# A change to a kernel

A Trainium2 kernel in raw Bass. Each change is traced through the code before it is run; then its result is given, and at the end why.

## The inputs

From the reference program:

~~~python
kernel_name = 'mk_adaln_d1_jaxref_r8_d6f58e'
~~~

The reference program's inputs, by name, type and shape:

~~~text
L0_attn_x: float32 [4, 512, 128]
L0_attn_w_qkv: float32 [384, 128]
L0_attn_b_qkv: float32 [384]
L0_attn_w_out: float32 [128, 128]
L0_attn_b_out: float32 [128]
L0_attn_q_gamma: float32 [16, 8]
L0_attn_k_gamma: float32 [16, 8]
L0_ffn_w_gate: float32 [352, 128]
L0_ffn_w_up: float32 [352, 128]
L0_ffn_w_down: float32 [128, 352]
L0_c: float32 [4, 128]
L0_wmod: float32 [128, 768]
~~~

## The kernel

This version passes the check below. Parts that the changes do not touch are left out, as marked.

~~~python
from contextlib import ExitStack
import numpy as np
import concourse.bass as bass
from concourse import mybir
F32 = mybir.dt.float32
BF16 = mybir.dt.bfloat16
I32 = mybir.dt.int32
ALU = mybir.AluOpType
ACT = mybir.ActivationFunctionType
AX = mybir.AxisListType
P = 128
QB = 16
LN_EPS = 1e-5
# ... lines 14 to 20 left out
LN1_STATS, LN1_RSTD, LN1_APPLY, X_TURN, X_MODULATE = 0, 1, 2, 3, 4
PROJECT = (5, 13)
# ... lines 23 to 33 stand in the diff
W_SCALE, W_ROUND, W_TURN, W_COPY = (25, 27, 29), (26, 28, 30), (8, 10, 12), (9, 11, 13)
def rope_tables(length, heads, dim):
    half = dim // 2
    inv = (1.0 / ROPE_THETA ** (np.arange(half, dtype=np.float32) / half)).astype(np.float32)
# ... lines 38 to 43 left out
def adaln_block(nc, x_in, w_qkv, b_qkv, w_out, b_out, q_gamma, k_gamma, w_gate, w_up, w_down, c_in, w_mod, out):
    B, L, C = x_in.shape
    H, D = q_gamma.shape
    I = w_gate.shape[0]
    T = L // P
    G = H // 4
    U = G * T
    NI = (I + P - 1) // P
    IH = I // 2
    IL = I - (NI - 1) * P
    NX, NH = C // QB, I // QB
    SLOTS = 6
    K_ROWS = 96
    STACK_LOADS = 2 * 3
    MAX_ROW = SLOTS * D
    CONSTS = 7
    SCALE = 1.0 / float(np.sqrt(np.float32(D)))
    assert C == P and H * D == P and L == 512 and I % (2 * QB) == 0
    ctx = ExitStack()
    with ctx:
        def sb(name, shape, dt=F32):
            return ctx.enter_context(nc.sbuf_tensor(name, shape, dt))
        def psum(name, shape, dt=F32):
            return ctx.enter_context(nc.psum_tensor(name, shape, dt))
        def sem(name):
            return ctx.enter_context(nc.semaphore(name))
# ... lines 70 to 80 left out
        parts_dram = nc.dram_tensor("parts_scratch", (2, 3, D, H, L), BF16, kind="Internal").ap()
        x_sb = sb("x_sb", [P, B, T, C])
# ... lines 83 to 102 left out
        modb = sb("modb", [P, B, 4, C])
# ... lines 104 to 109 left out
        mv = sb("mv", [P, 2, T, 2])
        lnv = sb("lnv", [P, 2, T])
        rstd = sb("rstd", [P, 2, T])
# ... lines 113 to 121 left out
        q_stack = sb("q_stack", [K_ROWS, 2, H, L], BF16)
        k_stack = sb("k_stack", [K_ROWS, 2, H, L], BF16)
        v_sb = sb("v_sb", [P, 2, T * H, 32])
        probs = sb("probs", [P, 4, 2, L])
        oT = sb("oT", [P, L])
        den = sb("den", [P, T * 4])
        o_tok = sb("o_tok", [P, T, C])
        xr = sb("xr", [P, 2, T, C])
        attn_out = sb("attn_out", [P, T, C])
        o_cT = attn_out[:, :, :].rearrange("p t c -> p (t c)")
        x2 = sb("x2", [P, 2, T, C])
        mod_t1, mod_t2 = x2[:, 0], x2[:, 1]
        WQ = T * C
        n2 = sb("n2", [P, T, C])
        h2 = n2[:, :, :].rearrange("p t c -> p (t c)")
        amax = sb("amax", [P, WQ // QB])
# ... lines 138 to 143 left out
        xq = h2
        xqT = sb("xqT", [P, L])
# ... lines 146 to 153 left out
        hq = sb("hq", [P, NI * P])
        hqT = sb("hqT", [P, NI, P])
        ffn_out = sb("ffn_out", [P, C])
        sc = psum("scores", [P, 2, 2, L])
        ps_o = psum("ps_o", [P, L])
        ps_p = psum("ps_p", [P, L])
        ps_t = psum("ps_t", [P, L])
# ... lines 161 to 177 left out
        s_ln2_stats, s_ln2_rstd = sem("ln2_stats_ready"), sem("ln2_rstd_ready")
# ... lines 179 to 182 left out
        s_t_full, s_t_free = sem("tail_bank_full"), sem("tail_bank_free")
# ... lines 184 to 193 left out
        s_pv = sem("pv_done")
        s_ot = sem("o_copied")
        s_xr = sem("residual_base_ready")
        s_x2 = sem("x2_ready")
        s_h2 = sem("h2_ready")
        s_qa = sem("quant_scaled")
        s_qb = sem("quant_rounded")
        s_sig_e, s_sig_c, s_sig = sem("sigmoid_exp_done"), sem("sigmoid_capped"), sem("sigmoid_done")
        s_hid = sem("hidden_ready")
        s_mx_full, s_mx_free = sem("max_scores_full"), sem("max_scores_free")
        s_mx_step = sem("max_split_step")
        s_mx_turned, s_mx_parts, s_mx_stored = sem("max_turned"), sem("max_parts_ready"), sem("max_rows_stored")
        s_y = sem("y_ready")
        s_out = [sem(f"output_stored_{i}") for i in range(2)]
        P0, T0, F0 = 2, B, 3
        XT_USE, Q_USE, QSS_USE, K_USE, KSS_USE, V_USE = range(6)
        FIRST_ORDER = (XT_USE, Q_USE, K_USE, V_USE, QSS_USE, KSS_USE)
        def parts_done(p, s, i=2):
            return 3 * (2 * p + s) + i + 1
# ... lines 213 to 216 left out
        def p_bank(p, i):
            if p == 0 and i in (K_USE, KSS_USE):
                return ps_o
            return ps_f if p == 0 and i == V_USE else ps_p
        def project_at(p, s):
# ... lines 222 to 266 stand in the diff
            return 3 + q_order[key]
        block = ctx.enter_context(nc.Block())
        @block.sync
        def _(sp):
            sp.dma_start(x_sb[:, 0], x_in[0].rearrange("(t p) c -> p t c", p=P)).then_inc(s_x[0], 16)
            sp.dma_start(ident[:, :], ident_dram).then_inc(s_w, 16)
            sp.dma_start(w_rows[:, 0:3, :], w_qkv.rearrange("(i p) c -> p i c", p=C)).then_inc(s_w, 16)
            sp.dma_start(w_rows[:, 3, :], w_out).then_inc(s_w, 16)
            sp.dma_start(cT[:, :], c_in.rearrange("b c -> c b"), allow_slow_non_contiguous=True).then_inc(s_small, 16)
            sp.dma_start(wmod, w_mod).then_inc(s_small, 16)
# ... lines 277 to 300 left out
            def store_parts(p, s):
# ... lines 302 to 312 left out
                src = parts_dram[s].rearrange("a d h n -> a d (h n)")
                for first, count, q_part in ((0, 3, 0), (3, 2, 1), (5, 1, 2)):
                    rows = stack[first * D:(first + count) * D, par].rearrange("r h n -> r (h n)")
                    if s:
                        sp.dma_start(rows, src[0:count].rearrange("a d m -> (a d) m")).then_inc(s_stack[par], 16)
                    else:
                        same = src[q_part].unsqueeze(0).broadcast_to([count, D, H * L])
                        sp.dma_start(rows, same).then_inc(s_stack[par], 16)
            def max_rows(b):
                sp.wait_ge(s_mx_parts, b + 1)
                for i in range(3):
                    row = q_stack[MAX_ROW + i:MAX_ROW + i + 1, b % 2].rearrange("o h (t n) -> o (h t) n", t=T)
                    sp.dma_start(row, max_parts[:, i, :]).then_inc(s_mx_stored, 16)
            def store_out(f, t):
                sp.wait_ge(s_y, T * f + t + 1)
                sp.dma_start(out[f, t * P:(t + 1) * P, :], x2[:, f % 2, t, :]).then_inc(s_out[f % 2], 16)
            for b in range(-1, B + 2):
                if b == 0:
                    sp.wait_ge(s_flag, 1)
                    unsafe = sp.value_load(flag[0:1, 0:1], min_val=0, max_val=1)
                if 0 <= b < B:
                    with sp.If(unsafe > 0):
                        max_rows(b)
                for tick in range(2 * U):
                    for s in range(2):
                        if b + 1 < B and tick == project_at(b + 1, s) + PARTS:
# ... lines 339 to 348 stand in the diff
        def _(pe):
            def bank(full, free, use):
                if use:
                    pe.wait_ge(free, use)
# ... lines 353 to 366 left out
            def ffn_weights(i):
                pe.wait_ge(s_qb, i + 1)
                bank(s_f_full, s_f_free, i)
                for n in range(NI):
                    at = (i * NI + n) * P
# ... lines 372 to 394 left out
            def values(p):
                if p:
                    pe.wait_ge(s_rms_read, 2 * p + 2)
                for t in range(T):
                    ins = pe.matmul(p_bank(p, V_USE)[:, t * P:(t + 1) * P], hT[:, t * P:(t + 1) * P], w_T[:, 2, :],
# ... lines 400 to 414 stand in the diff
                if b:
                    pe.wait_ge(s_exp, 2 * U * b)
                for h in range(H):
                    if H * b + h:
                        pe.wait_ge(s_mx_free, H * b + h)
                    for t in range(T):
                        ins = pe.matmul(sc[:, t // 2, t % 2, :], q_stack[0:MAX_ROW, b % 2, h, t * P:(t + 1) * P],
                                        k_stack[0:MAX_ROW, b % 2, h, :], start=True, stop=True)
                    ins.then_inc(s_mx_full, 1)
                pe.wait_ge(s_mx_free, H * (b + 1))
# ... lines 425 to 465 stand in the diff
                psum_bank, _, free, _, need = ffn_bank(f, key, t)
                if need:
# ... lines 468 to 475 stand in the diff
            def hq_turn(f, t):
                pe.wait_ge(s_qb, quant(f, t) + 1)
                out_bank = ffn_use(f, "h", t)
                for n in range(NI):
                    ins = pe.transpose(out_bank[:, n * P:(n + 1) * P], hq[:, n * P:(n + 1) * P], ident[:, :])
                ins.then_inc(s_f_full, 1)
            def down(f, t):
                pe.wait_ge(s_f_free, ffn_bank(f, "h", t)[3] + 1)
                out_bank = ffn_use(f, "d", t)
                for n in range(NI):
                    ins = pe.matmul(out_bank[:, 0:C], hqT[:, n, :], wd_T[:, n, :], start=(n == 0), stop=(n == NI - 1))
                ins.then_inc(s_f_full, 1)
            for b in range(-1, B + 2):
# ... lines 489 to 496 left out
                for tick in range(2 * U):
                    u, second = divmod(tick, 2)
                    if 0 <= b < B:
                        if not second and u + 1 < U:
                            scores(b, u + 1, 0)
# ... lines 502 to 510 stand in the diff
                        for s in range(2):
                            if tick == project_at(b + 1, s):
# ... lines 513 to 516 left out
                            values(b + 1)
                    if b == 0 and tick in MOD_ROWS:
# ... lines 519 to 541 stand in the diff
            def link(ins):
                nonlocal steps
                steps += 1
                ins.then_inc(s_act, 1)
                act.wait_ge(s_act, steps)
            act.preload_act_table_set("natural_log_exp_and_others")
            act.wait_ge(s_small, 32)
            act.activation(sil_e[:, :], cT[:, :], ACT.Exp, scale=-1.0).then_inc(s_sil_e, 1)
# ... lines 550 to 560 stand in the diff
                               scale=1.0 / D).then_inc(s_rms_read, 1)
                act.wait_ge(s_rms_read, 2 * p + s + 1)
                act.activation(rms_inv[:, s, :], rms_inv[:, s, :], ACT.Exp, scale=-0.5).then_inc(s_rms, 1)
            def softmax_exp(b, u, j):
                n = 2 * (U * b + u) + j
                act.wait_ge(s_sc, n + 1)
                if n >= 4:
                    act.wait_ge(s_pv, n // 2 - 1)
                act.activation(probs[:, n % 4], sc[:, j], ACT.Exp).then_inc(s_exp, 1)
            def copy_gate_up(f, t, half):
                psum_bank, full, free, n, _ = ffn_bank(f, f"g{half}", t)
                act.wait_ge(full, n + 1)
                if T * f + t >= 2 and half == 0:
                    act.wait_ge(s_hid, T * f + t - 1)
                act.activation(gu[:, t % 2, :, half * IH:(half + 1) * IH],
                               psum_bank[:, 0:2 * IH].rearrange("p (a n) -> p a n", a=2), ACT.Copy).then_inc(free, 1)
                if half:
                    act.wait_ge(free, n + 1)
                    act.activation(sig[:, t % 2], gu[:, t % 2, 0, :], ACT.Exp, scale=-1.0).then_inc(s_sig_e, 1)
            def sigmoid(f, t):
                act.wait_ge(s_sig_c, T * f + t + 1)
                link(act.activation(sig[:, t % 2], sig[:, t % 2], ACT.Ln, bias=1.0))
                act.activation(sig[:, t % 2], sig[:, t % 2], ACT.Exp, scale=-1.0).then_inc(s_sig, 1)
            for b in range(-1, B + 2):
                for n in range(2) if 0 <= b < B else ():
                    softmax_exp(b, 0, n)
                for tick in range(2 * U):
                    if 0 <= b < B and tick + 2 < 2 * U:
                        softmax_exp(b, tick // 2 + 1, tick % 2)
                    if b + 1 < B:
                        if tick == LN1_RSTD:
                            norm_rstd(0, b + 1)
                        for s in range(2):
                            if tick == project_at(b + 1, s) + RMS:
# ... lines 595 to 609 stand in the diff
            def link(ins):
                nonlocal steps
                steps += 1
                ins.then_inc(s_dve, 1)
                dve.wait_ge(s_dve, steps)
            dve.memset(q_stack[:, 0].rearrange("p h n -> p (h n)").bitcast(F32), 0.0).then_inc(s_q0, 1)
# ... lines 616 to 630 left out
            dve.tensor_copy(w_T[:, :, :].rearrange("p i c -> p (i c)"), ps_p[:, :]).then_inc(s_w_T, 1)
            dve.wait_ge(s_p_full, 2)
            dve.tensor_copy(shift_a[:, :], ps_p[:, 0:B])
            dve.tensor_scalar(scale_a[:, :], ps_p[:, B:2 * B], 1.0, None, ALU.add).then_inc(s_mod_a, 1)
            dve.wait_ge(s_mod_a, 1)
            def score_bound():
                dve.wait_ge(s_const, 16 * CONSTS)
                link(dve.tensor_tensor(gam_rows[0:1, 0, :], gam_rows[0:1, 0, :], gam_rows[0:1, 1, :], ALU.mult))
                link(dve.tensor_reduce(bound[0:1, 0:1], gam_rows[0:1, 0, :], AX.X, ALU.max, apply_absolute_value=True))
# ... lines 640 to 650 stand in the diff
                dve.wait_ge(s_ln1_rstd, p + 1)
                for t in range(T):
                    ins = dve.tensor_scalar(xn[:, t, :], x_sb[:, p, t, :], mv[:, 0, t, 0:1], rstd[:, 0, t:t + 1],
                                            ALU.subtract, ALU.mult)
                ins.then_inc(s_xn, 1)
            def x_modulate(p):
                dve.wait_ge(s_p_full, p_use(p, XT_USE) + 1)
                dve.tensor_scalar(hT[:, :], ps_p[:, :], scale_a[:, p:p + 1], shift_a[:, p:p + 1],
                                  ALU.mult, ALU.add).then_inc(s_hT, 1)
# ... lines 660 to 672 left out
            def normalise(p, s):
# ... lines 674 to 684 left out
                ins = dve.tensor_tensor(rest[:, :], normed, parts[:, s, 0, :], ALU.subtract)
# ... lines 686 to 693 left out
            def values(p):
# ... lines 695 to 701 left out
                for t in range(T):
                    ins = dve.tensor_tensor(v_sb[:, p % 2, t * H:(t + 1) * H, 0:D],
# ... lines 704 to 720 left out
            def quant_scale(src, blocks, count):
                slot = count % 2
                if count >= 2:
                    dve.wait_ge(s_qb, count - 1)
                n = blocks * QB
                s3 = src.rearrange("p (b k) -> p b k", k=QB)
                wide = lambda a: a.unsqueeze(2).broadcast_to([P, blocks, QB])
                link(dve.tensor_reduce(amax[:, 0:blocks], s3, AX.X, ALU.max, apply_absolute_value=True))
                dve.tensor_scalar(bscale[:, slot, 0:blocks], amax[:, 0:blocks], 1.0 / 6.0, 1e-12, ALU.mult, ALU.max)
                link(dve.tensor_scalar(bshrunk[:, 0:blocks], amax[:, 0:blocks], TIE_DOWN / 6.0, 1e-12 * TIE_DOWN,
                                       ALU.mult, ALU.max))
                link(dve.reciprocal(brecip[:, 0:blocks], bshrunk[:, 0:blocks]))
                link(dve.tensor_tensor(qn[:, slot, 0:n].rearrange("p (b k) -> p b k", k=QB), s3,
                                       wide(brecip[:, 0:blocks]), ALU.mult))
                link(dve.tensor_scalar(qm[:, slot, 0:n].bitcast(I32), qn[:, slot, 0:n].bitcast(I32), EXP_MASK, None,
                                       ALU.bitwise_and))
                dve.tensor_scalar(qm[:, slot, 0:n], qm[:, slot, 0:n], 1.0, HALF_STEP, ALU.max, ALU.mult).then_inc(s_qa, 1)
# ... lines 738 to 748 left out
            def row_maxima(b):
# ... lines 750 to 756 left out
                dve.tensor_copy(max_turned[:, :], sc[0:H * T, 0, 0, 0:P]).then_inc(s_mx_step, 1)
# ... lines 758 to 763 left out
                dve.tensor_copy(max_parts[:, 1, :], max_rest[:, :]).then_inc(s_mx_step, 1)
# ... lines 765 to 804 stand in the diff
            def hidden(f, t):
                dve.wait_ge(s_sig, T * f + t + 1)
                link(dve.tensor_tensor(hid[:, :], gu[:, t % 2, 0, :], sig[:, t % 2], ALU.mult))
                dve.tensor_tensor(hid[:, :], gu[:, t % 2, 1, :], hid[:, :], ALU.mult).then_inc(s_hid, 1)
                dve.wait_ge(s_hid, T * f + t + 1)
                quant_scale(hid[:, :], NH, quant(f, t))
            def copy_hq(f, t):
                psum_bank, full, free, n, _ = ffn_bank(f, "h", t)
                dve.wait_ge(full, n + 1)
                dve.tensor_copy(hqT[:, :, :].rearrange("p n c -> p (n c)"), psum_bank[:, 0:NI * P]).then_inc(free, 1)
            def gate_out(f, t):
                psum_bank, full, free, n, _ = ffn_bank(f, "d", t)
                dve.wait_ge(full, n + 1)
                if T * f + t:
                    dve.wait_ge(s_y, T * f + t)
                dve.tensor_tensor(ffn_out[:, :], psum_bank[:, 0:C], modb[:, f, 3, :], ALU.mult).then_inc(free, 1)
            for b in range(-1, B + 2):
# ... lines 822 to 824 left out
                if 0 <= b < B:
# ... lines 826 to 851 stand in the diff
                            x_modulate(p)
# ... lines 853 to 863 left out
                    if b == 0 and tick in W_SCALE:
# ... lines 865 to 891 stand in the diff
            def link(ins):
                nonlocal steps
                steps += 1
                ins.then_inc(s_pool, 1)
                pool.wait_ge(s_pool, steps)
# ... lines 897 to 916 left out
            def square(p, s):
# ... lines 918 to 920 left out
                pool.tensor_tensor(rot_sq[:, s, :], rot[:, s, :], rot[:, s, :], ALU.mult).then_inc(s_sq, 1)
# ... lines 922 to 926 left out
            def residual_base(p):
                if p == 0:
                    pool.wait_ge(s_mod, 1)
# ... lines 930 to 940 stand in the diff
                    pool.wait_ge(s_qb, count)
                pool.wait_ge(s_qa, count + 1)
                link(pool.tensor_tensor(qr[:, 0:n], qn[:, slot, 0:n], qm[:, slot, 0:n], ALU.add))
                link(pool.tensor_tensor(qr[:, 0:n], qr[:, 0:n], qm[:, slot, 0:n], ALU.subtract))
                pool.tensor_tensor(dst.rearrange("p (b k) -> p b k", k=QB), qr[:, 0:n].rearrange("p (b k) -> p b k", k=QB),
                                   bscale[:, slot, 0:blocks].unsqueeze(2).broadcast_to([P, blocks, QB]),
                                   ALU.mult).then_inc(s_qb, 1)
            def add_residual(f, t):
                _, _, free, n, _ = ffn_bank(f, "d", t)
                pool.wait_ge(free, n + 1)
# ... lines 951 to 969 stand in the diff
                                square(b + 1, s)
# ... lines 971 to 999 left out
~~~

## The check

Each version is built for the chip and then run in the instruction-level simulator with its race detector on. The run must end, and the outputs must be finite and agree with the reference within bounds. A version can fail by a data race, a semaphore race, a deadlock, NaN or inf, wrong values, a read of memory that it has not written, or a refusal by the build. The simulator fills memory that was never written with NaN and refuses most reads of bytes that still belong to an earlier tile. The race detector takes semaphore waits and drains, with what follows from them, as order. Queue order serves between TensorE's matmuls and transposes, except in the row-tile case below; on another engine it does not order a compute instruction's write after an earlier compute instruction's read, whatever the distance. It also counts as data races, when nothing orders them, two engines on one PSUM bank and 32-partition quadrant, reads included; two matmuls from different row tiles of one tiling mode into one bank and quadrant; and two Pool instructions in which different Q7 cores both read or both write the same 16 partitions, the cores being counted from each operand's start partition. A wait on an engine's compute instruction covers its earlier compute instructions. Most reads of SBUF or PSUM bytes last written under another tensor's name are refused, padding included.

## Change 1, to the kernel above

~~~diff
--- before.py
+++ after.py
@@ -23,11 +23,12 @@
 FIRST_PROJECT = (5, 6)
 TERMS, SQUARE, SUM_SQUARES, RMS, NORMALISE, SPLIT, PARTS = 1, 2, 5, 6, 7, 9, 10
 VALUES, FIRST_VALUES, BOUND = 21, 7, 9
-TAIL_COPY, TAIL_TURN, TAIL_DIVIDE = 0, 1, 2
-CHANNELS_TURN, CHANNELS_COPY, PROJECT_OUT, GATE_A, RESIDUAL = 3, 4, 5, 6, 7
-LN2_STATS, LN2_RSTD, LN2_APPLY = 8, 9, 10
-XQ_SCALE, XQ_ROUND, XQ_TURN, XQ_COPY = 13, 15, 19, 20
-TILE_FIRST, TILE_PITCH, LATE_PITCH = 21, 8, 4
+COPY, TURN, DIVIDE, C_TURN, C_COPY, PROJECT_OUT, GATE_A, RESIDUAL = range(8)
+LN2_STATS, LN2_RSTD, LN2_APPLY, XQ_SCALE, XQ_ROUND, XQ_TURN, XQ_COPY, FIRST, PITCH = range(8, 17)
+WHOLE = (0, 1, 2, 3, 4, 5, 6, 7, 8, 9, 10, 13, 15, 20, 20, 22, 8)
+BEFORE_LAST = (0, 1, 2, 3, 4, 5, 6, 7, 8, 9, 10, 13, 15, 19, 20, 21, 4)
+HALF_1 = (0, 1, 2, 3, 4, 5, 6, 7, 8, 9, 10, 11, 12, 15, 16, 17, 4)
+HALF_2 = (0, 1, 2, 3, 4, 5, 6, 7, 8, 9, 10, 11, 12, 15, 16, 17, 4)
 GATE_UP, GU_COPY, CAP, SIGMOID, HIDDEN, ROUND = (0, 2), (1, 3), 4, 5, 6, 8
 H_TURN, H_COPY, DOWN, GATE_B, ADD, STORE = 12, 13, 14, 15, 16, 17
 MOD_ROWS, CLEAR_SECOND, MOD_FINISH, BASE_0 = (1, 3, 5, 7), 8, 11, 16
@@ -222,45 +223,53 @@
             return (PROJECT if p else FIRST_PROJECT)[s]
         def values_at(p):
             return VALUES if p else FIRST_VALUES
-        def tile_at(f, t):
-            return TILE_FIRST + (TILE_PITCH if f < B - 2 else LATE_PITCH) * t
-        def following(b, tick):
-            return [(f, 2 * U * (b - 1 - f) + tick) for f in (b - 2, b - 1) if 0 <= f < B]
+        jobs = [(b, 0, T) for b in range(B - 1)] + [(B - 1, 0, T // 2), (B - 1, T // 2, T // 2)]
+        J = len(jobs)
+        stages = [WHOLE] * (B - 2) + [BEFORE_LAST, HALF_1, HALF_2]
+        def units_done(j, g):
+            b, t0, nt = jobs[j]
+            return U * b + G * t0 + nt * (g + 1)
+        def groups_due(b, tick, stage):
+            return [(j, g) for j in range(J) for g in range(G)
+                    if 2 * U * b + tick - 2 * units_done(j, g) == stages[j][stage]]
+        def jobs_due(b, tick, stage):
+            return [j for j in range(J) if 2 * U * b + tick - 2 * units_done(j, G - 1) == stages[j][stage]]
+        def tiles_due(b, tick, after):
+            return [(f, t0 + i) for j, (f, t0, nt) in enumerate(jobs) for i in range(nt)
+                    if 2 * U * b + tick - 2 * units_done(j, G - 1) == stages[j][FIRST] + stages[j][PITCH] * i + after]
         t_order, f_order, g_order, q_order = {}, {}, {}, {}
         for b in range(B + 2):
             for tick in range(2 * U):
-                for g in range(G - 1):
-                    if b < B and tick == 2 * T * (g + 1) + TAIL_TURN:
-                        t_order[b, "g", g] = len(t_order)
-                for f, r in following(b, tick):
-                    for key, at in (((f, "g", G - 1), TAIL_TURN), ((f, "c"), CHANNELS_TURN), ((f, "p"), PROJECT_OUT),
-                                    ((f, "x"), XQ_TURN)):
-                        if r == at:
-                            t_order[key] = len(t_order)
-                    if r == XQ_SCALE:
-                        q_order[f, "x"] = len(q_order)
-                    for t in range(T):
-                        for key, at in (("g0", GATE_UP[0]), ("g1", GATE_UP[1]), ("h", H_TURN), ("d", DOWN)):
-                            if r == tile_at(f, t) + at:
-                                order = g_order if key[0] == "g" and f >= B - 2 else f_order
-                                order[f, key, t] = len(order)
-                        if r == tile_at(f, t) + HIDDEN:
-                            q_order[f, t] = len(q_order)
+                for j, g in groups_due(b, tick, TURN):
+                    t_order[j, "g", g] = len(t_order)
+                for key, stage in (("c", C_TURN), ("p", PROJECT_OUT), ("x", XQ_TURN)):
+                    for j in jobs_due(b, tick, stage):
+                        t_order[j, key] = len(t_order)
+                for j in jobs_due(b, tick, XQ_SCALE):
+                    q_order[j, "x"] = len(q_order)
+                for key, after in (("g0", GATE_UP[0]), ("g1", GATE_UP[1]), ("h", H_TURN), ("d", DOWN)):
+                    for f, t in tiles_due(b, tick, after):
+                        order = g_order if key[0] == "g" and f >= B - 2 else f_order
+                        order[f, key, t] = len(order)
+                for f, t in tiles_due(b, tick, HIDDEN):
+                    q_order[f, t] = len(q_order)
         def ffn_bank(f, key, t):
             gate = key[0] == "g" and f >= B - 2
             order, base = (g_order, 0) if gate else (f_order, F0)
             full, free = (s_g_full, s_g_free) if gate else (s_f_full, s_f_free)
             late = (sc[:, 0, 0], sc[:, 0, 1], sc[:, 1, 0], sc[:, 1, 1]) if gate else (ps_f[:, :], ps_o[:, :], ps_t[:, :])
-            def bank_of(f, k):
-                if f == B - 1:
+            def bank_of(f, t, k):
+                if f == B - 1 and t >= T // 2:
                     return k % len(late)
                 return len(late) if gate else 0
             n = order[f, key, t]
-            mine = bank_of(f, n)
-            before = [i for (g, _, _), i in order.items() if i < n and bank_of(g, i) == mine]
+            mine = bank_of(f, t, n)
+            before = [i for (g, _, u), i in order.items() if i < n and bank_of(g, u, i) == mine]
             need = base + 1 + max(before) if before else base
-            bank = ps_p[:, :] if gate and f < B - 1 else late[mine]
+            bank = ps_p[:, :] if mine == 4 else late[mine]
             return bank, full, free, base + n, need
+        def job_of(f, t):
+            return max(j for j in range(J) if jobs[j][0] == f and jobs[j][1] <= t)
         def t_use(*key):
             return T0 + t_order[key]
         def quant(*key):
@@ -339,10 +348,8 @@
                             store_parts(b + 1, s)
                     if b == 0 and tick == CLEAR_SECOND + 1:
                         load_ffn_weights()
-                    for f, r in following(b, tick):
-                        for t in range(T):
-                            if r == tile_at(f, t) + STORE:
-                                store_out(f, t)
+                    for f, t in tiles_due(b, tick, STORE):
+                        store_out(f, t)
             for i in range(2):
                 sp.wait_ge(s_out[i], 16 * T * ((B - i + 1) // 2))
         @block.tensor
@@ -400,15 +407,24 @@
                                     start=True, stop=True)
                 ins.then_inc(s_p_full, 1)
             def scores(b, u, j):
-                g, kt, n = u // T, u % T, 2 * (U * b + u) + j
+                n = 2 * (U * b + u) + j
                 if u == 0 and j == 0:
                     pe.wait_ge(s_stack[b % 2], 16 * STACK_LOADS * (b // 2 + 1))
                 if n >= 2:
                     pe.wait_ge(s_exp, n - 1)
-                for i in range(2):
-                    h = 4 * g + 2 * j + i
-                    ins = pe.matmul(sc[:, j, i, :], k_stack[:, b % 2, h, kt * P:(kt + 1) * P],
-                                    q_stack[:, b % 2, h, :], start=True, stop=True)
+                if b < B - 1:
+                    g, kt = u // T, u % T
+                    for i in range(2):
+                        h = 4 * g + 2 * j + i
+                        ins = pe.matmul(sc[:, j, i, :], k_stack[:, b % 2, h, kt * P:(kt + 1) * P],
+                                        q_stack[:, b % 2, h, :], start=True, stop=True)
+                else:
+                    half, g, kt = 2 * u // U, u * 2 // T % G, 2 * u % T + j
+                    for i in range(4):
+                        h, at = 4 * g + i, i % 2 * (L // 2)
+                        ins = pe.matmul(sc[:, j, i // 2, at:at + L // 2], k_stack[:, b % 2, h, kt * P:(kt + 1) * P],
+                                        q_stack[:, b % 2, h, half * (L // 2):(half + 1) * (L // 2)],
+                                        start=True, stop=True)
                 ins.then_inc(s_sc, 1)
             def row_maxima(b):
                 pe.wait_ge(s_stack[b % 2], 16 * STACK_LOADS * (b // 2 + 1))
@@ -425,41 +441,58 @@
                 pe.transpose(sc[0:H * T, 0, 0, 0:P], neg_max[:, :], ident[:, :]).then_inc(s_mx_turned, 1)
                 pe.wait_ge(s_mx_stored, 16 * 3 * (b + 1))
             def weigh_values(b, u):
-                g, kt, n = u // T, u % T, U * b + u
+                n = U * b + u
                 pe.wait_ge(s_exp, 2 * n + 2)
                 if u == 0:
                     pe.wait_ge(s_v, b + 1)
-                if kt == 0 and G * b + g:
-                    pe.wait_ge(s_ot, G * b + g)
-                for i in range(4):
-                    ins = pe.matmul(ps_o[32 * i:32 * i + 32, :], v_sb[:, b % 2, kt * H + 4 * g + i, :],
-                                    probs[:, (2 * n + i // 2) % 4, i % 2, :], start=(kt == 0), stop=(kt == T - 1))
+                if b < B - 1:
+                    g, kt = u // T, u % T
+                    if kt == 0 and G * b + g:
+                        pe.wait_ge(s_ot, G * b + g)
+                    for i in range(4):
+                        ins = pe.matmul(ps_o[32 * i:32 * i + 32, :], v_sb[:, b % 2, kt * H + 4 * g + i, :],
+                                        probs[:, (2 * n + i // 2) % 4, i % 2, :], start=(kt == 0), stop=(kt == T - 1))
+                else:
+                    half, g = 2 * u // U, u * 2 // T % G
+                    if 2 * u % T == 0:
+                        pe.wait_ge(s_ot, G * (b + half) + g)
+                    for j in range(2):
+                        kt = 2 * u % T + j
+                        for i in range(4):
+                            at = i % 2 * (L // 2)
+                            ins = pe.matmul(ps_o[32 * i:32 * i + 32, 0:L // 2],
+                                            v_sb[:, b % 2, kt * H + 4 * g + i, :],
+                                            probs[:, (2 * n + j) % 4, i // 2, at:at + L // 2],
+                                            start=(kt == 0), stop=(kt == T - 1))
                 ins.then_inc(s_pv, 1)
-            def group_turn(b, g):
-                if b == 0 and g == 0:
+            def group_turn(j, g):
+                if j == 0 and g == 0:
                     pe.wait_ge(s_const, 16 * CONSTS)
-                pe.wait_ge(s_ot, G * b + g + 1)
-                bank(s_t_full, s_t_free, t_use(b, "g", g))
+                pe.wait_ge(s_ot, G * j + g + 1)
+                bank(s_t_full, s_t_free, t_use(j, "g", g))
                 width = 4 * (D + 1)
-                for t in range(T):
+                for t in range(jobs[j][2]):
                     ins = pe.matmul(ps_t[:, t * width:(t + 1) * width], oT[:, t * P:(t + 1) * P], sel[:, :],
                                     start=True, stop=True)
                 ins.then_inc(s_t_full, 1)
-            def channels_turn(b):
-                bank(s_t_full, s_t_free, t_use(b, "c"))
-                for t in range(T):
+            def channels_turn(j):
+                _, t0, nt = jobs[j]
+                bank(s_t_full, s_t_free, t_use(j, "c"))
+                for t in range(t0, t0 + nt):
                     ins = pe.transpose(ps_t[:, t * P:(t + 1) * P], o_tok[:, t, :], ident[:, :])
                 ins.then_inc(s_t_full, 1)
-            def project_out(b):
-                bank(s_t_full, s_t_free, t_use(b, "p"))
-                for t in range(T):
+            def project_out(j):
+                _, t0, nt = jobs[j]
+                bank(s_t_full, s_t_free, t_use(j, "p"))
+                for t in range(t0, t0 + nt):
                     ins = pe.matmul(ps_t[:, t * P:(t + 1) * P], o_cT[:, t * P:(t + 1) * P], w_T[:, 3, :],
                                     start=True, stop=True)
                 ins.then_inc(s_t_full, 1)
-            def xq_turn(f):
-                pe.wait_ge(s_qb, quant(f, "x") + 1)
-                bank(s_t_full, s_t_free, t_use(f, "x"))
-                for t in range(T):
+            def xq_turn(j):
+                _, t0, nt = jobs[j]
+                pe.wait_ge(s_qb, quant(j, "x") + 1)
+                bank(s_t_full, s_t_free, t_use(j, "x"))
+                for t in range(t0, t0 + nt):
                     ins = pe.transpose(ps_t[:, t * P:(t + 1) * P], xq[:, t * C:(t + 1) * C], ident[:, :])
                 ins.then_inc(s_t_full, 1)
             def ffn_use(f, key, t):
@@ -468,8 +501,8 @@
                     pe.wait_ge(free, need)
                 return psum_bank
             def gate_up(f, t, half):
-                if t == 0 and half == 0:
-                    pe.wait_ge(s_t_free, t_use(f, "x") + 1)
+                if half == 0:
+                    pe.wait_ge(s_t_free, t_use(job_of(f, t), "x") + 1)
                 out_bank = ffn_use(f, f"g{half}", t)
                 pe.matmul(out_bank[:, 0:2 * IH], xqT[:, t * P:(t + 1) * P], wgu[:, half].rearrange("p a n -> p (a n)"),
                           start=True, stop=True).then_inc(ffn_bank(f, f"g{half}", t)[1], 1)
@@ -502,9 +535,8 @@
                             scores(b, u + 1, 1)
                         if second:
                             weigh_values(b, u)
-                        for g in range(G - 1):
-                            if tick == 2 * T * (g + 1) + TAIL_TURN:
-                                group_turn(b, g)
+                    for j, g in groups_due(b, tick, TURN):
+                        group_turn(j, g)
                     if b + 1 < B:
                         if tick == X_TURN:
                             x_turn(b + 1)
@@ -519,23 +551,16 @@
                         mod_rows(MOD_ROWS.index(tick))
                     if b == 1 and tick in W_TURN:
                         ffn_weights(W_TURN.index(tick))
-                    for f, r in following(b, tick):
-                        if r == TAIL_TURN:
-                            group_turn(f, G - 1)
-                        if r == CHANNELS_TURN:
-                            channels_turn(f)
-                        if r == PROJECT_OUT:
-                            project_out(f)
-                        if r == XQ_TURN:
-                            xq_turn(f)
-                        for t in range(T):
-                            for half in range(2):
-                                if r == tile_at(f, t) + GATE_UP[half]:
-                                    gate_up(f, t, half)
-                            if r == tile_at(f, t) + H_TURN:
-                                hq_turn(f, t)
-                            if r == tile_at(f, t) + DOWN:
-                                down(f, t)
+                    for stage, step in ((C_TURN, channels_turn), (PROJECT_OUT, project_out), (XQ_TURN, xq_turn)):
+                        for j in jobs_due(b, tick, stage):
+                            step(j)
+                    for half in range(2):
+                        for f, t in tiles_due(b, tick, GATE_UP[half]):
+                            gate_up(f, t, half)
+                    for f, t in tiles_due(b, tick, H_TURN):
+                        hq_turn(f, t)
+                    for f, t in tiles_due(b, tick, DOWN):
+                        down(f, t)
         @block.scalar
         def _(act):
             steps = 0
@@ -550,11 +575,11 @@
             def mod_copy(b):
                 act.wait_ge(s_t_full, b + 1)
                 act.activation(modb[:, b].rearrange("p a c -> p (a c)"), ps_t[:, :], ACT.Copy).then_inc(s_t_free, 1)
-            def norm_rstd(which, n):
+            def norm_rstd(which, n, t0=0, nt=T):
                 stats, ready = ((s_ln1_stats, s_ln1_rstd), (s_ln2_stats, s_ln2_rstd))[which]
                 act.wait_ge(stats, n + 1)
-                link(act.activation(lnv[:, which], mv[:, which, :, 1], ACT.Ln, bias=LN_EPS))
-                act.activation(rstd[:, which], lnv[:, which], ACT.Exp, scale=-0.5).then_inc(ready, 1)
+                link(act.activation(lnv[:, which, t0:t0 + nt], mv[:, which, t0:t0 + nt, 1], ACT.Ln, bias=LN_EPS))
+                act.activation(rstd[:, which, t0:t0 + nt], lnv[:, which, t0:t0 + nt], ACT.Exp, scale=-0.5).then_inc(ready, 1)
             def rms(p, s):
                 act.wait_ge(s_p_full, p_use(p, (QSS_USE, KSS_USE)[s]) + 1)
                 act.activation(rms_inv[:, s, :], p_bank(p, (QSS_USE, KSS_USE)[s])[:, :], ACT.Ln, bias=RMS_EPS,
@@ -595,15 +620,13 @@
                                 rms(b + 1, s)
                     if b == 0 and tick - 1 in MOD_ROWS:
                         mod_copy(MOD_ROWS.index(tick - 1))
-                    for f, r in following(b, tick):
-                        if r == LN2_RSTD:
-                            norm_rstd(1, f)
-                        for t in range(T):
-                            for half in range(2):
-                                if r == tile_at(f, t) + GU_COPY[half]:
-                                    copy_gate_up(f, t, half)
-                            if r == tile_at(f, t) + SIGMOID:
-                                sigmoid(f, t)
+                    for j in jobs_due(b, tick, LN2_RSTD):
+                        norm_rstd(1, j, *jobs[j][1:])
+                    for half in range(2):
+                        for f, t in tiles_due(b, tick, GU_COPY[half]):
+                            copy_gate_up(f, t, half)
+                    for f, t in tiles_due(b, tick, SIGMOID):
+                        sigmoid(f, t)
         @block.vector
         def _(dve):
             steps = 0
@@ -640,11 +663,11 @@
                 dve.tensor_scalar(flag[:, :], bound[0:1, 0:1], SAFE_SCORE / (D * SCALE), None,
                                   ALU.is_gt).then_inc(s_flag, 1)
                 link(dve.tensor_scalar(gam[:, 0:1], gam[:, 0:1], SCALE, None, ALU.mult))
-            def layer_stats(which, n, src):
-                for t in range(T):
+            def layer_stats(which, src, t0=0, nt=T):
+                for t in range(t0, t0 + nt):
                     ins = dve.bn_stats(st[:, which, t, :], src[:, t, :])
                 link(ins)
-                for t in range(T):
+                for t in range(t0, t0 + nt):
                     ins = dve.bn_aggr(mv[:, which, t, :], st[:, which, t, :])
                 ins.then_inc((s_ln1_stats, s_ln2_stats)[which], 1)
             def ln1_apply(p):
@@ -765,40 +788,60 @@
                 dve.wait_ge(s_mx_step, 4 * b + 4)
                 dve.tensor_tensor(max_parts[:, 2, :], max_rest[:, :], max_parts[:, 1, :],
                                   ALU.subtract).then_inc(s_mx_parts, 1)
-            def copy_o(b, g):
-                dve.wait_ge(s_pv, U * b + T * (g + 1))
-                if G * b + g:
-                    last = t_use(b, "g", g - 1) if g else t_use(b - 1, "g", G - 1)
+            def copy_o(j, g):
+                n = jobs[j][2] * P
+                dve.wait_ge(s_pv, units_done(j, g))
+                if G * j + g:
+                    last = t_use(j, "g", g - 1) if g else t_use(j - 1, "g", G - 1)
                     dve.wait_ge(s_t_full, last + 1)
-                dve.tensor_copy(oT[:, :], ps_o[:, :]).then_inc(s_ot, 1)
-            def divide(b, g):
-                dve.wait_ge(s_t_full, t_use(b, "g", g) + 1)
-                o = ps_t[:, 0:T * 4 * (D + 1)].rearrange("p (t j r) -> p t j r", t=T, j=4)
-                link(dve.reciprocal(den[:, :].rearrange("p (t j o) -> p t j o", t=T, o=1), o[:, :, :, D:D + 1]))
-                dst = o_tok[:, :, 4 * D * g:4 * D * (g + 1)].rearrange("p t (j d) -> p t j d", d=D)
-                wide = den[:, :].rearrange("p (t j o) -> p t j o", t=T, o=1).broadcast_to([P, T, 4, D])
-                dve.tensor_tensor(dst, o[:, :, :, 0:D], wide, ALU.mult).then_inc(s_t_free, 1)
-            def channels_copy(b):
-                dve.wait_ge(s_t_full, t_use(b, "c") + 1)
-                if b:
-                    dve.wait_ge(s_x2, b)
-                dve.tensor_copy(o_cT, ps_t[:, :]).then_inc(s_t_free, 1)
-            def gate_a(b):
-                dve.wait_ge(s_t_full, t_use(b, "p") + 1)
-                dve.tensor_tensor(attn_out[:, :, :], ps_t[:, :].rearrange("p (t c) -> p t c", t=T),
-                                  modb[:, b, 0, :].unsqueeze(1).broadcast_to([P, T, C]), ALU.mult).then_inc(s_t_free, 1)
-            def ln2_apply(f):
-                dve.wait_ge(s_ln2_rstd, f + 1)
-                if f:
-                    dve.wait_ge(s_t_full, t_use(f - 1, "x") + 1)
-                for t in range(T):
-                    ins = dve.scalar_tensor_tensor(n2[:, t, :], x2[:, f % 2, t, :], mv[:, 1, t, 0:1], modb[:, f, 2, :],
+                dve.tensor_copy(oT[:, 0:n], ps_o[:, 0:n]).then_inc(s_ot, 1)
+            def divide(j, g):
+                _, t0, nt = jobs[j]
+                dve.wait_ge(s_t_full, t_use(j, "g", g) + 1)
+                o = ps_t[:, 0:nt * 4 * (D + 1)].rearrange("p (t j r) -> p t j r", t=nt, j=4)
+                inverse = den[:, 0:nt * 4].rearrange("p (t j o) -> p t j o", t=nt, o=1)
+                link(dve.reciprocal(inverse, o[:, :, :, D:D + 1]))
+                dst = o_tok[:, t0:t0 + nt, 4 * D * g:4 * D * (g + 1)].rearrange("p t (j d) -> p t j d", d=D)
+                dve.tensor_tensor(dst, o[:, :, :, 0:D], inverse.broadcast_to([P, nt, 4, D]), ALU.mult).then_inc(s_t_free, 1)
+            def channels_copy(j):
+                _, t0, nt = jobs[j]
+                dve.wait_ge(s_t_full, t_use(j, "c") + 1)
+                if j:
+                    dve.wait_ge(s_x2, j)
+                at = slice(t0 * P, (t0 + nt) * P)
+                dve.tensor_copy(o_cT[:, at], ps_t[:, at]).then_inc(s_t_free, 1)
+            def gate_a(j):
+                b, t0, nt = jobs[j]
+                dve.wait_ge(s_t_full, t_use(j, "p") + 1)
+                at = slice(t0, t0 + nt)
+                dve.tensor_tensor(attn_out[:, at, :], ps_t[:, :].rearrange("p (t c) -> p t c", t=T)[:, at, :],
+                                  modb[:, b, 0, :].unsqueeze(1).broadcast_to([P, nt, C]), ALU.mult).then_inc(s_t_free, 1)
+            def ln2_stats(j):
+                b, t0, nt = jobs[j]
+                dve.wait_ge(s_x2, j + 1)
+                layer_stats(1, x2[:, b % 2], t0, nt)
+            def ln2_apply(j):
+                b, t0, nt = jobs[j]
+                dve.wait_ge(s_ln2_rstd, j + 1)
+                if j:
+                    dve.wait_ge(s_t_full, t_use(j - 1, "x") + 1)
+                for t in range(t0, t0 + nt):
+                    ins = dve.scalar_tensor_tensor(n2[:, t, :], x2[:, b % 2, t, :], mv[:, 1, t, 0:1], modb[:, b, 2, :],
                                                    ALU.subtract, ALU.mult)
                 link(ins)
-                for t in range(T):
-                    ins = dve.scalar_tensor_tensor(n2[:, t, :], n2[:, t, :], rstd[:, 1, t:t + 1], modb[:, f, 1, :],
+                for t in range(t0, t0 + nt):
+                    ins = dve.scalar_tensor_tensor(n2[:, t, :], n2[:, t, :], rstd[:, 1, t:t + 1], modb[:, b, 1, :],
                                                    ALU.mult, ALU.add)
                 ins.then_inc(s_h2, 1)
+            def xq_scale(j):
+                _, t0, nt = jobs[j]
+                dve.wait_ge(s_h2, j + 1)
+                quant_scale(h2[:, t0 * C:(t0 + nt) * C], nt * NX, quant(j, "x"))
+            def xq_copy(j):
+                _, t0, nt = jobs[j]
+                dve.wait_ge(s_t_full, t_use(j, "x") + 1)
+                at = slice(t0 * P, (t0 + nt) * P)
+                dve.tensor_copy(xqT[:, at], ps_t[:, at]).then_inc(s_t_free, 1)
             def cap(f, t):
                 dve.wait_ge(s_sig_e, T * f + t + 1)
                 dve.tensor_scalar(sig[:, t % 2], sig[:, t % 2], SIG_CAP, None, ALU.min).then_inc(s_sig_c, 1)
@@ -826,26 +869,20 @@
                     with dve.If(unsafe > 0):
                         row_maxima(b)
                 for tick in range(2 * U):
-                    if 0 <= b < B:
-                        for g in range(G - 1):
-                            if tick == 2 * T * (g + 1) + TAIL_COPY:
-                                copy_o(b, g)
-                            if tick == 2 * T * (g + 1) + TAIL_DIVIDE:
-                                divide(b, g)
-                    for f, r in following(b, tick):
-                        if r == TAIL_COPY:
-                            copy_o(f, G - 1)
-                        if r == TAIL_DIVIDE:
-                            divide(f, G - 1)
-                        if r == CHANNELS_COPY:
-                            channels_copy(f)
-                        if r == GATE_A:
-                            gate_a(f)
+                    for stage, step in ((COPY, copy_o), (DIVIDE, divide)):
+                        for j, g in groups_due(b, tick, stage):
+                            step(j, g)
+                    for stage, step in ((C_COPY, channels_copy), (GATE_A, gate_a), (XQ_COPY, xq_copy)):
+                        for j in jobs_due(b, tick, stage):
+                            step(j)
+                    for after, step in ((H_COPY, copy_hq), (GATE_B, gate_out), (CAP, cap)):
+                        for f, t in tiles_due(b, tick, after):
+                            step(f, t)
                     if b + 1 < B:
                         p = b + 1
                         if tick == LN1_STATS and p:
                             dve.wait_ge(s_x[p], 16)
-                            layer_stats(0, p, x_sb[:, p])
+                            layer_stats(0, x_sb[:, p])
                         if tick == LN1_APPLY:
                             ln1_apply(p)
                         if tick == X_MODULATE:
@@ -865,27 +902,11 @@
                         ffn_weight_scale(W_SCALE.index(tick))
                     if b == 1 and tick in W_COPY:
                         ffn_weight_copy(W_COPY.index(tick))
-                    for f, r in following(b, tick):
-                        if r == LN2_STATS:
-                            dve.wait_ge(s_x2, f + 1)
-                            layer_stats(1, f, x2[:, f % 2])
-                        if r == LN2_APPLY:
-                            ln2_apply(f)
-                        if r == XQ_SCALE:
-                            dve.wait_ge(s_h2, f + 1)
-                            quant_scale(h2, T * NX, quant(f, "x"))
-                        if r == XQ_COPY:
-                            dve.wait_ge(s_t_full, t_use(f, "x") + 1)
-                            dve.tensor_copy(xqT[:, :], ps_t[:, :]).then_inc(s_t_free, 1)
-                        for t in range(T):
-                            if r == tile_at(f, t) + CAP:
-                                cap(f, t)
-                            if r == tile_at(f, t) + HIDDEN:
-                                hidden(f, t)
-                            if r == tile_at(f, t) + H_COPY:
-                                copy_hq(f, t)
-                            if r == tile_at(f, t) + GATE_B:
-                                gate_out(f, t)
+                    for stage, step in ((LN2_STATS, ln2_stats), (LN2_APPLY, ln2_apply), (XQ_SCALE, xq_scale)):
+                        for j in jobs_due(b, tick, stage):
+                            step(j)
+                    for f, t in tiles_due(b, tick, HIDDEN):
+                        hidden(f, t)
         @block.gpsimd
         def _(pool):
             steps = 0
@@ -930,11 +951,14 @@
                 pool.wait_ge(s_x[p], 16)
                 link(pool.tensor_tensor(xr[:, p % 2], x_sb[:, p], gate_bo[:, p, :].unsqueeze(1).broadcast_to([P, T, C]),
                                         ALU.add))
-            def residual(b):
+            def residual(j):
+                b, t0, nt = jobs[j]
                 if b >= 2:
                     pool.wait_ge(s_out[b % 2], 16 * T * (b // 2))
-                pool.wait_ge(s_t_free, t_use(b, "p") + 1)
-                pool.tensor_tensor(x2[:, b % 2], attn_out[:, :, :], xr[:, b % 2], ALU.add).then_inc(s_x2, 1)
+                pool.wait_ge(s_t_free, t_use(j, "p") + 1)
+                at = slice(t0, t0 + nt)
+                pool.tensor_tensor(x2[:, b % 2, at, :], attn_out[:, at, :], xr[:, b % 2, at, :],
+                                   ALU.add).then_inc(s_x2, 1)
             def quant_round(dst, blocks, count):
                 n, slot = blocks * QB, count % 2
                 if count:
@@ -951,19 +975,18 @@
                 pool.tensor_tensor(x2[:, f % 2, t, :], ffn_out[:, :], x2[:, f % 2, t, :], ALU.add).then_inc(s_y, 1)
             for b in range(-1, B + 2):
                 for tick in range(2 * U):
-                    for f, r in following(b, tick):
-                        if r == RESIDUAL:
-                            residual(f)
-                        if r == XQ_ROUND:
-                            quant_round(xq, T * NX, quant(f, "x"))
-                        for t in range(T):
-                            if r == tile_at(f, t) + ROUND:
-                                if T * f + t:
-                                    last = ffn_bank(f, "h", t - 1) if t else ffn_bank(f - 1, "h", T - 1)
-                                    pool.wait_ge(last[1], last[3] + 1)
-                                quant_round(hq[:, 0:I], NH, quant(f, t))
-                            if r == tile_at(f, t) + ADD:
-                                add_residual(f, t)
+                    for j in jobs_due(b, tick, RESIDUAL):
+                        residual(j)
+                    for j in jobs_due(b, tick, XQ_ROUND):
+                        _, t0, nt = jobs[j]
+                        quant_round(xq[:, t0 * C:(t0 + nt) * C], nt * NX, quant(j, "x"))
+                    for f, t in tiles_due(b, tick, ROUND):
+                        if T * f + t:
+                            last = ffn_bank(f, "h", t - 1) if t else ffn_bank(f - 1, "h", T - 1)
+                            pool.wait_ge(last[1], last[3] + 1)
+                        quant_round(hq[:, 0:I], NH, quant(f, t))
+                    for f, t in tiles_due(b, tick, ADD):
+                        add_residual(f, t)
                     if b + 1 < B:
                         for s in range(2):
                             if tick == project_at(b + 1, s) + SQUARE:
~~~

### Trace

**Step 1. The hunks, in order.**
- Constants: named ticks become indices into four 17-entry tuples, `WHOLE`, `BEFORE_LAST`, `HALF_1`, `HALF_2`.
- Schedule: `jobs`, `units_done`, `groups_due`, `jobs_due`, `tiles_due`. The last batch becomes two jobs of T//2 tiles. Orders feed `t_use`, `quant` and `ffn_bank` (banks `ps_f`, `ps_o`, `ps_t`, `ps_p`, `sc`).
- Sync: `store_out` by `tiles_due`.
- TensorE: last-batch `scores` and `weigh_values` work on 256 query columns of `sc`, `probs` and `ps_o`. The turns take a job. `gate_up` waits on `s_t_free` for every tile.
- ScalarE: `norm_rstd` takes tile ranges. The loop now does all gate copies of a tick, then all sigmoids.
- VectorE: `copy_o`, `divide`, `channels_copy`, `gate_a`, LN2 and xq steps are per job. The order inside a tick moves.
- Pool: `residual` and `quant_round` are per job.

**Step 2. Sizes.** L = 512 gives T = 4. `max_rows` puts three rows at `MAX_ROW` = 6D inside 96 rows, so D < 16. With `H * D == P` and G = H // 4, the candidates start at D = 8: H = 16, G = 4, U = 16, 2U = 32 ticks. `W_SCALE` reaches tick 30 and VALUES is 21, so 2U must exceed 30. The old tail ended at 21 + 12 + 17 = 50 and the loops run to b = B + 1, two blocks past the last batch, which fits 32 ticks and not 64. `MOD_ROWS` has four entries, one for each `modb[:, b]`, so B = 4. Absolute time is A = 32b + tick.

**Step 3. The tuples.** Each begins with 0..10 (indices 0 to 10), then six more: 17 entries. `BEFORE_LAST[FIRST]` = 21, pitch 4. `HALF_1[FIRST]` = 17, pitch 4. `stages` has (B-2) + 3 = 5 entries and `jobs` has 5.
Ends: job 2 has 2·units_done = 96. Job 3 has 2·(48 + 0 + 8) = 112. Job 4 has 2·(48 + 8 + 8) = 128.
Tile starts: (2,0..3) at 117, 121, 125, 129. (3,0) and (3,1) at 129, 133. (3,2) and (3,3) at 145, 149. Tiles (2,3) and (3,0) start on the same tick, which the old schedule never produced.

**Step 4. Do the last-batch scores cover every pair?** u = 0: half 0, g 0, kt = 0 and 1. u = 1: kt = 2 and 3. u = 7: g 3, kt = 2 and 3. u = 8: half 1, g 0. u = 15: half 1, g 3. Four heads times 256 columns fill two banks of `sc[:, j]`. Each matmul has `start=True` and nothing accumulates there, so clearing the bank's bits harms nothing. `weigh_values` reads `probs[:, (2 * n + j) % 4, i // 2, at:...]`, the slot and columns written. Each head i owns a quadrant of `ps_o`, and the zero region is per bank and quadrant (the Trainium skill, PSUM page), so kt = 0 starts each group cleanly.

**Step 5. ps_o and oT handover.** For u = 2 the wait is `s_ot >= 4*(3+0)+1` = 13, which is `copy_o(3, 0)`, at A = 100. That copy waits `s_pv >= units_done(3,0)` = 50, met by units 48 and 49. Its `oT` write waits for the turn of job 2's last group. These counts agree.

**Step 6. Is xqT overwritten early?** `xq_copy(3)` writes columns 0:256 at A = 128 after `s_t_full` for its turn at 127. Gates of (2,0) and (2,1) are issued by A = 123, earlier on TensorE, so the wait covers them. Gates of (2,3) read 384:512. No overlap.

**Step 7. Late banks.** `ps_o`, `ps_t` and `sc` go only to tiles with t >= 2 of the last batch, from A = 145. TensorE has by then waited `s_ot` in `group_turn(4, 3)`, all of `s_exp` in the last `weigh_values`, and `s_t_free` in `gate_up` through `job_of`. Both first-half tiles and batch 2 use `ps_p` and `ps_f`, serialised by `need`.

**Step 8. Do the two gates on one tick block TensorE?** At A = 129 `gate_up(2,3,0)` fills `ps_p`; `gate_up(3,0,0)` must wait `s_g_free` from ScalarE's copy of (2,3). That copy stands at A = 130 and waits `s_hid >= 4*2+3-1` = 10, meaning hidden(2,1), which VectorE reaches at 127 after sigmoid(2,1) at 126. So the copy runs and TensorE proceeds with (3,0). This point is not the stall.

**Step 9. ScalarE at A = 130.** The body reads: for each half, `copy_gate_up`; afterwards `for f, t in tiles_due(b, tick, SIGMOID): sigmoid(f, t)`. With `GU_COPY[0]` = 1, start 129 is due: (2,3) then (3,0). With `GU_COPY[1]` = 3, start 127: none. With SIGMOID = 5, start 125: (2,2). The queue is therefore copy(2,3,g0), copy(3,0,g0), sigmoid(2,2).

What does copy(3,0,g0) wait for? T*f + t = 12 and half = 0, so `act.wait_ge(s_hid, T * f + t - 1)` is `s_hid >= 11`. `s_hid` rises once per `hidden`. Tiles 0 to 9 give 10. The eleventh increment is tile 10, which is (2,2), on VectorE at 125 + 6 = 131. Tiles (2,3) and (3,0) come only at 135, behind it in the same queue.

`hidden(2,2)` opens with `dve.wait_ge(s_sig, T * f + t + 1)`, that is `s_sig >= 11`. The eleventh `s_sig` increment is the last activation of sigmoid(2,2). It sits behind the blocked wait on the same ScalarE queue.

**Step 10. Can anything break the ring?** Nothing printed increments `s_hid` or `s_sig` outside `hidden` and `sigmoid`. ScalarE's queue is strict FIFO in the Trainium skill (the TensorE page), and the blocked item is a wait in ScalarE's own program, so sigmoid(2,2) is never issued. In the old schedule the same wait was harmless: tile 10's sigmoid was at 125 + 5 = 130 and (3,0) started far later, at 128 + 21 = 149. For two tiles 4 ticks apart, tile i+2's copy falls 9 ticks after tile i's start, past its sigmoid at 5. Here tile 12 starts only 4 ticks after tile 10, so its copy at +5 ties with the sigmoid and the printed order puts the copy first.

**Step 11. Remaining places.** Quantiser order: `xq_scale(3)` and hidden(2,0) share A = 123, with xq first in both `q_order` and VectorE; Pool rounds at 124 and 125 in the same order. f-bank increments: VectorE drains h before d, as TensorE fills them. Operands are slices of existing tensors on engines that already used them. No earlier race or refusal appears.

**Step 12. Weighing.** The ring copy(3,0,g0) → hidden(2,2) → sigmoid(2,2) → copy(3,0,g0) rests on program order alone and so holds on every timing. It depends on U = 16, which the tick constants support. The run is expected to stop with ScalarE waiting on `s_hid` at 11, VectorE on `s_sig` at 11, and the last outputs unstored.

Verdict before the run: it deadlocks (chance of passing: 5 in 100).

### Result

The version deadlocked.

~~~text
DeadlockException: Deadlock detected!
simulate(): machine quiescent with 34 timeline(s) still parked — deadlock:
  core 0 I-1832: parked on SemWait { wait: SyncWait { sync_type: semaphore, id: 136, ant_name: Some("gate_bank_free"), wait_mode: sem_ge_imm, wait_value: Some(3), wait_reg: None }, receive_overhead_ns: 29 }
  core 0 I-231: parked on SemWait { wait: SyncWait { sync_type: semaphore, id: 164, ant_name: Some("y_ready"), wait_mode: sem_ge_imm, wait_value: Some(8), wait_reg: None }, receive_overhead_ns: 0 }
  core 0 I-2530: parked on SemWait { wait: SyncWait { sync_type: semaphore, id: 121, ant_name: Some("ln2_stats_ready"), wait_mode: sem_ge_imm, wait_value: Some(4), wait_reg: None }, receive_overhead_ns: 8 }
[cut]
~~~

## Trying a fix

The cut message shows TensorE at gate (2,1,g1) wanting `gate_bank_free` 3, ScalarE at job 3's `norm_rstd` wanting `ln2_stats_ready` 4, and sync at `store_out(1, 3)` wanting `y_ready` 8. Changed `residual(3)` stands at tick 112 + 7 = 119 but still waits `s_out[1] >= 64`; Pool adds tile (1,3) only at 110 + 16 = 126. Stats 4 needs that residual, and gate copy (2,1,g0) follows `norm_rstd`. The half needs only tiles 0 and 1 stored, count 32. Later stores share the semaphore, so sync must hold tile 2 until those land, which keeps 32 exact. Step 9's ring at 130 lies behind this and is real: `HALF_1` must start tiles at 21, so tile (3,0) starts at 133, four ticks after (2,3).

~~~diff
--- before.py
+++ after.py
@@ -28,5 +28,5 @@
 WHOLE = (0, 1, 2, 3, 4, 5, 6, 7, 8, 9, 10, 13, 15, 20, 20, 22, 8)
 BEFORE_LAST = (0, 1, 2, 3, 4, 5, 6, 7, 8, 9, 10, 13, 15, 19, 20, 21, 4)
-HALF_1 = (0, 1, 2, 3, 4, 5, 6, 7, 8, 9, 10, 11, 12, 15, 16, 17, 4)
+HALF_1 = (0, 1, 2, 3, 4, 5, 6, 7, 8, 9, 10, 11, 12, 15, 16, 21, 4)
 HALF_2 = (0, 1, 2, 3, 4, 5, 6, 7, 8, 9, 10, 11, 12, 15, 16, 17, 4)
 GATE_UP, GU_COPY, CAP, SIGMOID, HIDDEN, ROUND = (0, 2), (1, 3), 4, 5, 6, 8
@@ -334,4 +334,6 @@
                     sp.dma_start(row, max_parts[:, i, :]).then_inc(s_mx_stored, 16)
             def store_out(f, t):
+                if t == T // 2:
+                    sp.wait_ge(s_out[f % 2], 16 * (T * (f // 2) + t))
                 sp.wait_ge(s_y, T * f + t + 1)
                 sp.dma_start(out[f, t * P:(t + 1) * P, :], x2[:, f % 2, t, :]).then_inc(s_out[f % 2], 16)
@@ -955,5 +957,5 @@
                 b, t0, nt = jobs[j]
                 if b >= 2:
-                    pool.wait_ge(s_out[b % 2], 16 * T * (b // 2))
+                    pool.wait_ge(s_out[b % 2], 16 * (T * (b // 2 - 1) + t0 + nt))
                 pool.wait_ge(s_t_free, t_use(j, "p") + 1)
                 at = slice(t0, t0 + nt)
~~~

Tile (1,1) is added at 110, so Pool's wait for 32 at 119 looks backward; job 4 still waits for 64 at 135, after the add at 126. Store (1,2) is issued only after the first two land, so its increment cannot spoil the count. The gate copy of (3,0) at 134 follows `hidden(2,2)` at 131. Quantiser ties at 139 keep one order. The remaining risk is a race in the new half jobs that both deadlocks hid. Chance of passing: 75 in 100.

The patched version passed the check.

The run bears out that both rings are gone, with no race behind them; no hunk ran alone, and the patched version was not run on a chip. The patch cures the fault and keeps the two half jobs. It gives up some overlap: sync's queue now stops before tile 2 of each batch, though only batch 1's half count needs that, and tiles (3,0) and (3,1) start four ticks later. The try's "`HALF_1` must start tiles at 21" is too strict: by the code, any start or loop order that puts the copy of (3,0) behind sigmoid(2,2) on ScalarE's queue breaks that ring. 21 is the one value that was run.

## Why change 1 failed

The rule comes from the code: a wait must not precede, on its own queue, an instruction whose effect it needs. Before the change the residual of batch 3 stood at 135, after the add of batch 1's last tile at 125, so a wait for the whole batch looked backward.

The half count needs a second rule. Where several DMAs share a semaphore, an increment outside the count is safe only when ordered after the wait or after the counted ones; sync's hold supplies the latter.

The later ring has the same rule on ScalarE, where a wide gap between the tiles of batches 2 and 3 had kept the sigmoid ahead of the copy. A chip would hang too; not run.

The trace in hindsight. The forecast was right, but by a wrong cause: steps 9 and 10 decided it with a ring at tick 130, while Pool stops at 119, VectorE at 120 and ScalarE at 121 (the printed part of the message does not show the waits of Pool and VectorE; they follow from the code).

Step 8, "So the copy runs and TensorE proceeds": it never runs, since ScalarE is already parked. Step 12, "ScalarE waiting on `s_hid` at 11, VectorE on `s_sig` at 11": the message gives `ln2_stats_ready` 4, and VectorE by the code awaits `s_x2` 4. Step 11 never tested `residual`'s `s_out` wait. Step 2, "`W_SCALE` reaches tick 30", misreads the constants: `W_SCALE` is (25, 27, 29), and it is `W_ROUND` that reaches 30; the bound on 2U stands.

The ring itself recounts correctly as a second, later fault. No run showed it alone, since the patched version mends both at once. The results settle B = 4 only indirectly.

To carry over. When a schedule change moves one job earlier, recheck every buffer-reuse wait in it against the tick of the last release, especially a release that depends on a later instruction of the same queue. After finding one ring, look for others at earlier ticks.
